# A change to a kernel

A Trainium2 kernel in raw Bass for eight cores. Each change is traced through the code before it is run; then its result is given, and at the end why.

## The inputs

From the reference program:

~~~python
kernel_name = 'mk_seq_preln_d1_jaxref_1024_be196f'
def setup_inputs(seed: int = 0):
    np.random.seed(seed)
    _w = jnp.asarray
    def _L0_attn_setup():
        import jax, jax.numpy as jnp
        import numpy as np
        B, T, E = (2, 2048, 1024)
        H, DH = (16, 64)
        DKV = 256
        DR = 32
        def _rope(x):
            d = x.shape[-1]
            t = x.shape[-2]
            half = d // 2
            inv = 1.0 / 10000.0 ** (jnp.arange(half, dtype=jnp.float32) / half)
            ang = jnp.arange(t, dtype=jnp.float32)[:, None] * inv[None, :]
            cos, sin = (jnp.cos(ang), jnp.sin(ang))
            x1, x2 = (x[..., :half], x[..., half:])
            return jnp.concatenate([x1 * cos - x2 * sin, x2 * cos + x1 * sin], axis=-1)
        key = jax.random.key(seed)
        ks = jax.random.split(key, 9)
        s = 0.02
        return {'x': jax.random.normal(ks[0], (B, T, E), dtype=jnp.float32), 'Wq': jax.random.normal(ks[1], (E, H * DH), dtype=jnp.float32) * s, 'Wqr': jax.random.normal(ks[2], (E, H * DR), dtype=jnp.float32) * s, 'Wkr': jax.random.normal(ks[3], (E, DR), dtype=jnp.float32) * s, 'Wkvd': jax.random.normal(ks[4], (E, DKV), dtype=jnp.float32) * s, 'Wku': jax.random.normal(ks[5], (DKV, H * DH), dtype=jnp.float32) * s, 'Wvu': jax.random.normal(ks[6], (DKV, H * DH), dtype=jnp.float32) * s, 'Wo': jax.random.normal(ks[7], (E, E), dtype=jnp.float32) * s, 'lobo_log': jnp.zeros((H,), dtype=jnp.float32)}
    _L0_attn_in = _L0_attn_setup()
    def _L0_ffn_setup():
        import jax, jax.numpy as jnp
        import numpy as np
        HIDDEN = 1024
        INNER = 4096
        def _weight_quant(w):
            scale = 1.0 / jnp.clip(jnp.mean(jnp.abs(w)), 1e-05)
            wq = jnp.clip(jnp.round(w * scale), -1.0, 1.0) / scale
            return w + jax.lax.stop_gradient(wq - w)
        def _act_quant(x):
            scale = 127.0 / jnp.clip(jnp.max(jnp.abs(x), axis=-1, keepdims=True), 1e-05)
            xq = jnp.clip(jnp.round(x * scale), -128.0, 127.0) / scale
            return x + jax.lax.stop_gradient(xq - x)
        def _bitlinear(x, w):
            return jnp.einsum('bsi,oi->bso', _act_quant(x), _weight_quant(w))
        key = jax.random.key(seed)
        k0, k1, k2, k3 = jax.random.split(key, 4)
        x = jax.random.normal(k0, (4, 2048, HIDDEN), dtype=jnp.float32)
        w_gate = jax.random.normal(k1, (INNER, HIDDEN), dtype=jnp.float32) / np.sqrt(HIDDEN)
        w_up = jax.random.normal(k2, (INNER, HIDDEN), dtype=jnp.float32) / np.sqrt(HIDDEN)
        w_down = jax.random.normal(k3, (HIDDEN, INNER), dtype=jnp.float32) / np.sqrt(INNER)
        return {'x': x, 'w_gate': w_gate, 'w_up': w_up, 'w_down': w_down}
    _L0_ffn_in = _L0_ffn_setup()
    _d = {
        "L0_attn_x": _L0_attn_in["x"],
        "L0_attn_Wq": _L0_attn_in["Wq"],
        "L0_attn_Wqr": _L0_attn_in["Wqr"],
        "L0_attn_Wkr": _L0_attn_in["Wkr"],
        "L0_attn_Wkvd": _L0_attn_in["Wkvd"],
        "L0_attn_Wku": _L0_attn_in["Wku"],
        "L0_attn_Wvu": _L0_attn_in["Wvu"],
        "L0_attn_Wo": _L0_attn_in["Wo"],
        "L0_attn_lobo_log": _L0_attn_in["lobo_log"],
        "L0_ffn_w_gate": _L0_ffn_in["w_gate"],
        "L0_ffn_w_up": _L0_ffn_in["w_up"],
        "L0_ffn_w_down": _L0_ffn_in["w_down"],
    }
    _x0 = _d["L0_attn_x"]
    _d["L0_attn_x"] = jax.random.normal(jax.random.fold_in(jax.random.key(seed), 1), (16, 2048, 1024), dtype=_x0.dtype)
    del _x0
    return _d
~~~

## The kernel

This version passes the check below. Parts that the changes do not touch are left out, as marked.

~~~python
import math
from contextlib import ExitStack
import numpy as np
import ml_dtypes
import concourse.bass as bass
import concourse.mybir as mybir
from concourse.bass_utils import run_bass_kernel_spmd
F32 = mybir.dt.float32
BF16 = mybir.dt.bfloat16
FP8 = mybir.dt.float8e4
AF = mybir.ActivationFunctionType
ALU = mybir.AluOpType
AX = mybir.AxisListType
NCORE = 8
SEQ = 2
T = 2048
E = 1024
H, DH, DR, DKV = 16, 64, 32, 256
INNER = 4096
NST = 16
NTILE = SEQ * NST
NPAIR = H // 2
# ... lines 23 to 25 left out
MAGIC = 1.5 * 2.0 ** 23
def host_constants():
# ... lines 28 to 35 left out
    ang = np.arange(T, dtype=np.float64)[None, :] * inv[:, None]
    cos = np.concatenate([np.cos(ang), np.cos(ang)], axis=0)
    sin = np.concatenate([-np.sin(ang), np.sin(ang)], axis=0)
    c["c_tabq"] = np.concatenate(
        [np.full((DH, T), SCALE), cos * SCALE, sin * SCALE],
        axis=0).astype(np.float32)
    c["c_tabk"] = np.concatenate(
        [np.tile(cos, (4, 1)), np.tile(sin, (4, 1))],
        axis=1).astype(np.float32)
    return c
def build_program():
# ... lines 47 to 50 left out
    def din(name, shape, dtype):
        d[name] = nc.dram_tensor(name, shape, dtype, kind="ExternalInput").ap()
    def dscr(name, shape, dtype):
        return nc.dram_tensor(name, shape, dtype, kind="Internal").ap()
# ... lines 55 to 62 left out
    din("wgT", [E, INNER], F32)
    din("wuT", [E, INNER], F32)
    din("wdT", [INNER, E], F32)
# ... lines 66 to 68 left out
    din("c_tabq", [128, T], F32)
    din("c_tabk", [128, 2 * T], F32)
    out_d = nc.dram_tensor("out", [SEQ, T, E], F32, kind="ExternalOutput").ap()
    attnT_scr = dscr("attnT_scr", [SEQ, NPAIR, 128, T], BF16)
    w8_scr = dscr("w8_scr", [3, 128, 32768], FP8)
    wo_scr = dscr("wo_scr", [128, 8 * E], BF16)
    def sb(name, shape, dtype, scope=ctx):
        return scope.enter_context(nc.sbuf_tensor(name, shape, dtype))
    def pst(name, shape, dtype, scope=ctx):
        return scope.enter_context(nc.psum_tensor(name, shape, dtype))
    def sem(name):
        return ctx.enter_context(nc.semaphore(name))
    def sems(name, n):
        return [sem("%s%d" % (name, b)) for b in range(n)]
    def need(eng, s, n):
        if n > 0:
            eng.wait_ge(s, n)
    class Own:
        def __init__(self, name):
            self.s = sem(name)
            self.n = 0
        def count(self, inst):
            self.n += 1
            return inst.then_inc(self.s, 1)
        def settle(self, eng):
            if self.n:
                eng.wait_ge(self.s, self.n)
    vown = Own("vector_done")
    gown = Own("gpsimd_done")
    c_ident = sb("sb_c_ident", [128, 128], BF16)
    c_mask = sb("sb_c_mask", [128, 128], BF16)
    c_onesf = sb("sb_c_onesf", [128, 128], F32)
# ... lines 101 to 107 stand in the diff
    const_in = sem("const_in")
    lobo_exp = sem("lobo_exp")
    with nc.Block() as blk:
        @blk.sync
        def _(sync):
            for name, buf in (("c_ident", c_ident), ("c_mask", c_mask),
                              ("c_onesf", c_onesf), ("lobo4", lb4)):
                sync.dma_start(out=buf[:], in_=d[name]).then_inc(const_in, 16)
            sync.wait_ge(const_in, 16 * 4)
        @blk.scalar
        def _(scalar):
            scalar.wait_ge(const_in, 16 * 4)
            scalar.activation(out=c4[:], in_=lb4[:],
                              func=AF.Exp).then_inc(lobo_exp, 1)
        @blk.vector
        def _(vector):
            vown.count(vector.memset(epsc[:], EPS))
    att = ExitStack()
    hT = sb("hT", [128, 8 * T], BF16, att)
    V = sb("V", [128, NST * E], BF16, att)
    latT = sb("latT", [128, 2 * T], BF16, att)
# ... lines 129 to 132 left out
    wq32 = sb("wq32", [128, 8 * 256], F32, att)
    wqb = [sb("wqb%d" % b, [128, 8 * 256], BF16, att) for b in range(2)]
    QT = [[sb("QT%d%d" % (b, h), [128, T], BF16, att) for h in range(2)]
          for b in range(2)]
    KT = [[sb("KT%d%d" % (b, h), [128, T], BF16, att) for h in range(2)]
          for b in range(2)]
    tabq = sb("tabq", [128, T], F32, att)
    S = pst("S", [128, 4096], F32, att)
    hT3 = hT[:].rearrange("p (k t) -> p k t", k=8)
    latT3 = latT[:].rearrange("p (k t) -> p k t", k=2)
    a_x_in, a_st, a_std, a_h = (sems("a_x_in", 3), sem("a_stats"),
                                sem("a_std"), sem("a_h"))
    a_hT = sems("a_hT", 2)
    a_w_in, a_w = sems("a_w_in", 6), sem("a_w_bf16")
    a_wo_in, a_wo, a_wo_out = sems("a_wo_in", 2), sem("a_wo"), sems(
        "a_wo_out", 2)
    a_tab, a_kr_out = sem("a_tab_in"), sem("a_kr_out")
    a_lat_ps, a_lat = sem("a_lat_ps"), sem("a_lat")
    a_kr_ps, a_kr, a_krd = sem("a_kr_ps"), sem("a_kr_read"), sem("a_kr_done")
    a_v_ps, a_v = sem("a_v_ps"), sem("a_v")
    q_ps, q_ev = sem("q_ps"), sem("q_evicted")
    k_ps, k_ev = sem("k_ps"), sem("k_evicted")
    wq_in, wq_bf = sem("wq_in"), sem("wq_bf16")
    w_row, w_sum, w_mean = sem("w_row"), sem("w_sum"), sem("w_mean")
    def q_matmuls(tensor, ps, P, hd, c):
        for k in range(8):
            a = 256 * k + 128 * hd
            mm = tensor.matmul(
# ... lines 161 to 164 left out
    def k_matmuls(tensor, ps, p, hd, c):
        for k in range(2):
            a = E * k + 64 * (2 * p + hd)
            mm = tensor.matmul(
# ... lines 169 to 172 left out
    def q_evict(vector, ps, P, hd, c):
        vector.tensor_tensor(QT[P % 2][hd][:, 512 * c:512 * (c + 1)],
                             ps[:, 0:512], tabq[:, 512 * c:512 * (c + 1)],
                             ALU.mult).then_inc(q_ev, 1)
# ... lines 177 to 179 left out
    def load_wq(sync, P):
        p = P % NPAIR
        sync.dma_start(
            out=wq32[:].rearrange("p (k n) -> p k n", k=8),
            in_=d["wqp"].rearrange("(k p) n -> p k n", p=128)[
                :, :, 256 * p:256 * (p + 1)]).then_inc(wq_in, 16)
    def stage_prologue(s):
        sc = ExitStack()
# ... lines 188 to 202 left out
        with nc.Block() as blk:
            @blk.sync
            def _(sync):
# ... lines 206 to 227 left out
                for i in range(NST):
# ... lines 229 to 236 left out
                    if i == 4:
                        sync.wait_ge(wq_bf, P0 + 1)
# ... lines 239 to 256 left out
            def _(gpsimd):
                if s == 0:
                    for b, (src, dst) in enumerate(
# ... lines 260 to 262 left out
                        gpsimd.tensor_copy(out=dst[:],
                                           in_=src[:]).then_inc(a_w, 1)
                for x in range(2):
                    gpsimd.wait_ge(wq_in, 16 * (P0 + x + 1))
                    gpsimd.tensor_copy(out=wqb[x][:],
                                       in_=wq32[:]).then_inc(wq_bf, 1)
# ... lines 269 to 276 left out
            def _(vector):
# ... lines 278 to 292 left out
                def hidden(i):
# ... lines 294 to 299 left out
                    vector.tensor_scalar(
                        out=hb[i % 2][:], in0=xb[i % 3][:],
                        scalar1=mv[:, 2 * i:2 * i + 1],
                        scalar2=rs[:, i:i + 1], op0=ALU.subtract,
                        op1=ALU.mult).then_inc(a_h, 1)
                def rope(c):
# ... lines 306 to 309 left out
                    vown.count(vector.tensor_tensor(
                        kra[64:128, :], S[64:128, 1024:1536],
                        tabk[64:128, 512 * c:512 * (c + 1)], ALU.mult))
                    vector.tensor_tensor(
                        krb[64:128, :], S[64:128, 1536:2048],
                        tabk[64:128, T + 512 * c:T + 512 * (c + 1)],
                        ALU.mult).then_inc(a_kr, 1)
                    vown.settle(vector)
                    vector.wait_ge(a_kr, g + 1)
                    vector.tensor_tensor(
                        KT[0][0][64:128, 512 * c:512 * (c + 1)],
                        kra[64:128, :], krb[64:128, :],
                        ALU.add).then_inc(a_krd, 1)
                    vector.wait_ge(a_krd, g + 1)
                    for b, h in ((0, 1), (1, 0), (1, 1)):
                        vown.count(vector.tensor_copy(
# ... lines 326 to 328 left out
                for i in range(1, NST):
# ... lines 330 to 333 left out
                hidden(NST - 1)
                for c in (2, 3):
                    rope(c)
                if s == 0:
                    vector.wait_ge(a_tab, 16)
                for m in range(8):
                    c, hd = divmod(m, 2)
# ... lines 341 to 351 stand in the diff
                        scalar1=1.0 / (INNER * E), scalar2=EPS, op0=ALU.mult,
                        op1=ALU.max))
                    vown.settle(vector)
                    vector.reciprocal(sw[:, 0:3], mw[:, 0:3]).then_inc(
                        w_mean, 1)
            @blk.scalar
            def _(scalar):
                def roots(c):
                    for i in range(4 * c, 4 * c + 4):
                        scalar.wait_ge(a_st, NST * s + i + 1)
# ... lines 362 to 365 left out
                def evict(c):
                    g = 4 * s + c
                    scalar.wait_ge(a_lat_ps, g + 1)
                    scalar.copy(
                        out=latT3[:, :, 512 * c:512 * (c + 1)],
                        in_=S[:, 0:1024].rearrange("p (k t) -> p k t", k=2)
                    ).then_inc(a_lat, 1)
                    for i in range(4 * c, 4 * c + 4):
                        scalar.wait_ge(a_v_ps, NST * s + i + 1)
                        scalar.copy(out=V[:, E * i:E * (i + 1)],
                                    in_=S[:, 2048:3072]).then_inc(a_v, 1)
# ... lines 377 to 386 left out
                for m in range(8):
                    c, hd = divmod(m, 2)
# ... lines 389 to 391 left out
            def _(tensor):
                for c in range(4):
# ... lines 394 to 399 left out
                    for m in range(2):
                        for k in range(8):
                            mm = tensor.matmul(
# ... lines 403 to 408 left out
                    mm.then_inc(a_lat_ps, 1)
                    need(tensor, a_kr, g)
                    for m in range(2):
                        for k in range(8):
                            mm = tensor.matmul(
# ... lines 414 to 417 left out
                                rhs=hT[:, T * k + 512 * c:
                                       T * k + 512 * (c + 1)],
                                start=(k == 0), stop=(k == 7))
                    mm.then_inc(a_kr_ps, 1)
                    tensor.wait_ge(a_lat, g + 1)
                    for i in range(4 * c, 4 * c + 4):
                        need(tensor, a_v, NST * s + i)
                        for k in range(2):
                            for n in range(2):
                                mm = tensor.matmul(
                                    out=S[:, 2048 + 512 * n:
                                          2048 + 512 * (n + 1)],
                                    lhsT=latT[:, T * k + 128 * i:
                                              T * k + 128 * i + 128],
# ... lines 432 to 434 left out
                        mm.then_inc(a_v_ps, 1)
                tensor.wait_ge(wq_bf, P0 + 1)
                for m in range(8):
                    c, hd = divmod(m, 2)
                    need(tensor, k_ev, 8 * P0 + m)
                    k_matmuls(tensor, S[:, 3072:3584], 0, hd,
                              c).then_inc(k_ps, 1)
                    need(tensor, q_ev, 8 * P0 + m)
                    q_matmuls(tensor, S[:, 3584:4096], P0, hd, c).then_inc(
                        q_ps, 1)
                if s == 1:
                    tensor.wait_ge(w_row, 3)
                    tensor.matmul(out=S[:, 0:3], lhsT=c_onesf[:],
                                  rhs=prow[:, 0:3], start=True,
                                  stop=True).then_inc(w_sum, 1)
        sc.close()
    NG = 64
    class Unit:
        pass
# ... lines 454 to 461 stand in the diff
            if Gl < NG:
# ... lines 463 to 469 stand in the diff
                    npiece += 1
                    u.pieces.append((ring, col, min(1024, u.ki - col),
                                     hold[ring], npiece))
                    hold[ring] = (("exp", npiece),)
# ... lines 474 to 488 stand in the diff
    pv_ps = sem("pv_ps")
# ... lines 490 to 591 stand in the diff
                    for b in range(3):
                        sync.wait_ge(t_out[b], 16 * 32)
            @blk.tensor
            def _(tensor):
                def hold_for(waits):
                    for name, n in waits:
                        tensor.wait_ge(released[name], n)
                def scores(u):
                    q = QT[u.P % 2][u.hd]
                    kt = KT[u.P % 2][u.hd]
                    for slot, col, w, waits, k in u.pieces:
                        hold_for(waits)
                        o = 1024 * slot
                        for b in range(0, w, 512):
                            ww = min(512, w - b)
                            end = col + b + ww == u.ki
                            mm = tensor.matmul(
                                out=S[:, o + b:o + b + ww],
                                lhsT=q[:, 128 * u.i:128 * u.i + 128],
                                rhs=kt[:, col + b:col + b + ww],
                                start=True, stop=not end)
                        if end:
                            mm = tensor.matmul(
                                out=S[:, o + w - 128:o + w], lhsT=c_ident[:],
                                rhs=c_mask[:], start=False, stop=True)
# ... lines 617 to 634 stand in the diff
                        for part, src in enumerate((hi, lo)):
                            mm = tensor.matmul(
                                out=S[:, o + 128 * r:o + 128 * r + 128],
                                lhsT=src[Gl % 2][:, 128 * r:128 * r + 128],
# ... lines 639 to 645 stand in the diff
                            u = unit(Gl, n4)
                            if u.n == 0:
# ... lines 648 to 654 stand in the diff
                            slot, waits = kq_slot[m]
                            tensor.wait_ge(wq_bf, P + 1)
                            hold_for(waits)
                            o = 1024 * slot
                            k_matmuls(tensor, S[:, o:o + 512], P % NPAIR, hd,
# ... lines 660 to 746 stand in the diff
                            u = unit(Gl, n4)
                            U = 32 * u.P + u.n
                            scalar.wait_ge(s_nm, U + 1)
# ... lines 750 to 803 stand in the diff
                        h3 = hi[b][:].rearrange("p (u c) -> p u c", u=4)
                        l3 = lo[b][:].rearrange("p (u c) -> p u c", u=4)
                        gown.count(gpsimd.tensor_copy(out=h3, in_=rb))
# ... lines 807 to 832 stand in the diff
        stage_attention(s)
    att.close()
    ffn = ExitStack()
    f_w_in, f_wo_in = sems("f_w_in", 12), sem("f_wo_in")
    f_at_in, f_x_in = sems("f_at_in", 2), sems("f_x_in", 2)
    f_o_ps, f_x2, f_h2 = sem("f_o_ps"), sem("f_x2"), sem("f_h2")
    f_xq, f_xqT = sem("f_xq"), sems("f_xqT", 2)
    f_g_ps, f_u_ps, f_d_ps = sem("f_g_ps"), sem("f_u_ps"), sem("f_d_ps")
    f_gate, f_gup, f_q, f_gT = (sem("f_gate"), sem("f_gup"), sem("f_gupq"),
                                sem("f_gT"))
    f_o, f_out = sem("f_o"), sems("f_out", 2)
    f_var, f_std = sem("f_var"), sem("f_std")
# ... lines 845 to 869 left out
    with nc.Block() as blk:
# ... lines 871 to 932 left out
        def _(tensor):
            def project(t):
                tensor.wait_ge(f_at_in[t % 2], 16 * (t // 2 + 1))
                need(tensor, f_x2, t)
                for k in range(8):
                    for n in range(2):
                        mm = tensor.matmul(
# ... lines 940 to 943 left out
                mm.then_inc(f_o_ps, 1)
            tensor.wait_ge(f_wo_in, 16)
            project(0)
            for t in range(NTILE + 1):
                if t < NTILE:
                    tensor.wait_ge(f_xqT[t % 2], 16 * (t // 2 + 1))
                    for Q in range(4):
                        u = 4 * t + Q
                        for x, ps, wsb, free, done in (
# ... lines 953 to 957 left out
                            for k in range(8):
                                for n in range(2):
                                    a = INNER * k + 1024 * Q + 512 * n
                                    mm = tensor.matmul(
# ... lines 962 to 966 left out
                            mm.then_inc(done, 1)
                        if Q == 1 and t + 1 < NTILE:
                            project(t + 1)
                if t > 0:
# ... lines 971 to 975 left out
                    for k in range(32):
                        for n in range(2):
                            a = E * k + 512 * n
                            mm = tensor.matmul(
# ... lines 980 to 983 left out
                    mm.then_inc(f_d_ps, 1)
# ... lines 985 to 1003 left out
        def _(vector):
            def hidden(t):
# ... lines 1006 to 1008 left out
                vector.tensor_tensor(x2t[:], psO[:], xb[t % 2][:],
                                     ALU.add).then_inc(f_x2, 1)
# ... lines 1011 to 1048 left out
                vector.tensor_scalar(
                    out=xq[:], in0=h2[:], scalar1=MAGIC, scalar2=None,
                    op0=ALU.subtract).then_inc(f_xq, 1)
            def product(t, Q):
# ... lines 1053 to 1057 left out
                vector.tensor_tensor(gup[:, q4], psU[:], gates[u % 2][:],
                                     ALU.mult).then_inc(f_gup, 1)
# ... lines 1060 to 1063 left out
            def rounding(t):
# ... lines 1065 to 1082 left out
                for Q in range(4):
# ... lines 1084 to 1088 left out
                    vector.tensor_scalar(
                        out=gupq[:, q4], in0=gup[:, q4], scalar1=MAGIC,
                        scalar2=None, op0=ALU.subtract).then_inc(f_q, 1)
            def output(t):
# ... lines 1093 to 1095 left out
                vector.scalar_tensor_tensor(
                    out=osb[t % 2][:], in0=psD[:], scalar=fd[:, t:t + 1],
                    in1=x2[t % 3][:], op0=ALU.mult, op1=ALU.add).then_inc(
# ... lines 1099 to 1150 left out
~~~

## The check

Each version is built for the chip and then run in the instruction-level simulator with its race detector on. The run must end, and the outputs must be finite and agree with the reference within bounds. A version can fail by a data race, a semaphore race, a deadlock, NaN or inf, wrong values, a read of memory that it has not written, or a refusal by the build. The simulator fills memory that was never written with NaN and refuses most reads of bytes that still belong to an earlier tile.

## Change 1, to the kernel above

~~~diff
--- before.py
+++ after.py
@@ -101,7 +101,6 @@
     c4 = sb("c4", [128, 32], F32)
     lb4 = sb("lb4", [128, 32], F32)
     epsc = sb("epsc", [128, 1], F32)
-    accb = sb("accb", [128, 48], F32)
     prow = sb("prow", [128, 4], F32)
     mw = sb("mw", [128, 4], F32)
     sw = sb("sw", [128, 4], F32)
@@ -341,11 +340,6 @@
                     vector.wait_ge(q_ps, 8 * P0 + m + 1)
                     q_evict(vector, S[:, 3584:4096], P0, hd, c)
                 if s == 1:
-                    for wi in range(3):
-                        vector.tensor_reduce(
-                            out=prow[:, wi:wi + 1],
-                            in_=accb[:, 16 * wi:16 * wi + 16], axis=AX.X,
-                            op=ALU.add).then_inc(w_row, 1)
                     vector.wait_ge(w_sum, 1)
                     vown.count(vector.tensor_scalar(
                         out=mw[:, 0:3], in0=S[:, 0:3],
@@ -454,8 +448,8 @@
     units, kq_slot, pv_slot = [], {}, {}
     ring = 0
     npiece = 0
-    for Gg in range(SEQ * NG + SEQ):
-        sq, Gl = divmod(Gg, NG + 1)
+    for Gg in range(SEQ * (NG + 2)):
+        sq, Gl = divmod(Gg, NG + 2)
         if Gl == 0:
             hold = [(), (), (), ()]
         for n4 in range(4):
@@ -463,7 +457,8 @@
                 u = Unit()
                 u.P = NPAIR * sq + Gl // 8
                 u.n = 4 * (Gl % 8) + n4
-                u.i, u.hd = u.n // 2, u.n % 2
+                u.hd, u.r = n4 // 2, 1 - n4 % 2
+                u.i = 15 - Gl % 8 if u.r else Gl % 8
                 u.ki = 128 * (u.i + 1)
                 u.pieces = []
                 for col in range(0, u.ki, 1024):
@@ -474,15 +469,15 @@
                     ring = (ring + 1) % 4
                 u.last = npiece
                 units.append(u)
-            if n4 == 1 and Gl < NG - 8:
+            if n4 == 1 and Gl >= 2:
+                g = NG * sq + Gl - 2
+                pv_slot[g] = (ring, hold[ring])
+                hold[ring] = (("at", g + 1),)
+                ring = (ring + 1) % 4
+            if n4 == 3 and Gl < NG - 8:
                 m = 8 * (NPAIR * sq + Gl // 8 + 1) + Gl % 8
                 kq_slot[m] = (ring, hold[ring])
                 hold[ring] = (("q", m + 1), ("k", m + 1))
-                ring = (ring + 1) % 4
-            if n4 == 3 and Gl >= 1:
-                g = NG * sq + Gl - 1
-                pv_slot[g] = (ring, hold[ring])
-                hold[ring] = (("at", g + 1),)
                 ring = (ring + 1) % 4
     s_ps, s_nm, s_exp = sem("scores_ps"), sem("s_negmax"), sem("s_exp")
     p_T = sems("p_transposed", 4)
@@ -490,102 +485,91 @@
     d_sum, d_rec, d_hl = sem("den_sum"), sem("den_rec"), sem("den_hilo")
     r_ps, r_sb = sem("r_ps"), sem("r_sb")
     at_sb, at_out = sem("at_sb"), sems("at_out", 2)
-    w_in, w_abs = sems("w_abs_in", 2), sem("w_abs")
+    w_in, w_abs = sems("w_abs_in", 4), sem("w_abs")
     t_in, t_c, t_q, t_out = (sems("t_in", 4), sem("t_c"), sem("t_q"),
                              sems("t_out", 3))
     released = {"exp": s_exp, "q": q_ev, "k": k_ev, "at": at_sb}
     def weight_piece(c):
-        wi, k = divmod(c, 16)
-        w3 = d[("wgT", "wuT", "wdT")[wi]].rearrange("(k p) n -> p k n", p=128)
-        if wi == 2:
-            return w3[:, 2 * k:2 * k + 2, :]
-        return w3[:, k // 2:k // 2 + 1, 2048 * (k % 2):2048 * (k % 2 + 1)]
-    def ternary_count(Gl):
-        return (0, 1, 1, 1, 2, 2, 2, 3)[Gl % 8] if Gl < NG else 0
+        wi, a = divmod(c, 32)
+        w = d[("wgT", "wuT", "wdT")[wi]]
+        k, off = divmod(1024 * a, w.shape[1])
+        return w.rearrange("(k p) n -> p k n", p=128)[:, k, off:off + 1024]
+    def pieces_of(Gl):
+        a = 3 * (Gl // 2) + Gl % 2
+        return range(a, a + 1 + Gl % 2) if 0 <= Gl < NG else range(0)
     def stage_attention(s):
         sc = ExitStack()
-        Pb = [sb("P%d_%d" % (s, b), [128, T], BF16, sc) for b in range(4)]
-        PT = [[sb("PT%d_%d%d" % (s, b, h), [128, NST * 256], BF16, sc)
+        Pb = [sb("P%d_%d" % (s, b), [128, 1024 if b % 2 else T], BF16, sc)
+              for b in range(4)]
+        PT = [[sb("PT%d_%d%d" % (s, b, h), [128, 24 * 128], BF16, sc)
                for h in range(2)] for b in range(2)]
-        PT4 = [[PT[b][h][:].rearrange("p (r j q) -> p r j q", r=2, q=128)
-                for h in range(2)] for b in range(2)]
         nm = sb("nm%d" % s, [128, 8], F32, sc)
         nmt = sb("nmt%d" % s, [128, 4], F32, sc)
-        den = [sb("den%d_%d" % (s, b), [128, 8], F32, sc) for b in range(2)]
+        den = [sb("den%d_%d" % (s, b), [128, 6], F32, sc) for b in range(2)]
         dsum = [sb("dsum%d_%d" % (s, b), [128, 4], F32, sc) for b in range(2)]
         rec = [sb("rec%d_%d" % (s, b), [128, 4], F32, sc) for b in range(2)]
         hi = [sb("hi%d_%d" % (s, b), [128, 256], BF16, sc) for b in range(2)]
         lo = [sb("lo%d_%d" % (s, b), [128, 256], BF16, sc) for b in range(2)]
         Rs = sb("Rs%d" % s, [128, 256], F32, sc)
         atb = [sb("atb%d_%d" % (s, b), [128, 256], BF16, sc) for b in range(2)]
+        wr = [sb("wr%d_%d" % (s, b), [128, 1024], F32, sc) for b in range(4)]
         if s == 0:
-            wst = [sb("wst%d" % b, [128, 2048], F32, sc) for b in range(2)]
+            acc = sb("wacc", [128, 1024], F32, sc)
         else:
-            wr = [sb("wr%d" % b, [128, 1024], F32, sc) for b in range(4)]
             w8 = [sb("w8o%d" % b, [128, 1024], FP8, sc) for b in range(3)]
         def unit(Gl, n4):
             return units[32 * NPAIR * s + 4 * Gl + n4]
         with nc.Block() as blk:
             @blk.sync
             def _(sync):
-                stat = 0
-                tl = ts = 0
+                def load_weights(Gl):
+                    for c in pieces_of(Gl):
+                        if s == 0:
+                            need(sync, w_abs, c - 3)
+                        else:
+                            need(sync, t_q, c - 3)
+                        sync.dma_start(
+                            out=wr[c % 4][:], in_=weight_piece(c)).then_inc(
+                                (w_in if s == 0 else t_in)[c % 4], 16)
+                load_weights(0)
                 for Gl in range(NG + 2):
                     Gg = NG * s + Gl
                     for n4 in range(4):
                         if Gl < NG:
                             u = unit(Gl, n4)
                             sync.wait_ge(s_exp, u.last)
-                            if n4 < 2:
+                            if n4 == 0:
                                 need(sync, pv_ps, Gg - 1)
-                            r = n4 // 2
+                            o = 1024 * u.r
                             sync.dma_start_transpose(
-                                out=PT4[Gl % 2][u.hd][:, r, 0:u.i + 1, :],
+                                out=PT[Gl % 2][u.hd][:, o:o + u.ki].rearrange(
+                                    "p (j q) -> p j q", q=128),
                                 in_=Pb[n4][:, 0:u.ki]).then_inc(p_T[n4], 16)
                         if n4 == 0 and Gl % 8 == 1 and Gl < NG - 16:
                             P = NPAIR * s + Gl // 8 + 2
                             sync.wait_ge(wq_bf, P)
                             load_wq(sync, P)
-                        if n4 == 1 and Gl >= 2:
+                        if n4 == 2 and Gl >= 2:
                             p, g = divmod(Gl - 2, 8)
                             sync.wait_ge(at_sb, Gg - 1)
                             sync.dma_start(
-                                out=attnT_scr[s, p, :,
-                                              256 * g:256 * (g + 1)],
-                                in_=atb[Gl % 2][:]).then_inc(
-                                    at_out[Gl % 2], 16)
-                        if s == 0 and n4 == 3 and Gl < NG and Gl % 8 >= 2:
-                            need(sync, w_abs, stat - 1)
-                            sync.dma_start(
-                                out=wst[stat % 2][:].rearrange(
-                                    "p (k n) -> p k n",
-                                    k=(2 if stat >= 32 else 1)),
-                                in_=weight_piece(stat)).then_inc(
-                                    w_in[stat % 2], 16)
-                            stat += 1
-                        if s == 1 and n4 == 0:
-                            for x in range(ternary_count(Gl)):
-                                wi, a = divmod(tl, 32)
-                                src = d[("wgT", "wuT", "wdT")[wi]]
-                                k0, off = divmod(1024 * a, src.shape[1])
-                                need(sync, t_q, tl - 3)
-                                sync.dma_start(
-                                    out=wr[tl % 4][:],
-                                    in_=src.rearrange(
-                                        "(k p) n -> p k n", p=128)[
-                                            :, k0, off:off + 1024]).then_inc(
-                                                t_in[tl % 4], 16)
-                                tl += 1
-                        if s == 1 and n4 == 3 and Gl >= 1:
-                            for x in range(ternary_count(Gl - 1)):
-                                wi, a = divmod(ts, 32)
-                                sync.wait_ge(t_q, ts + 1)
+                                out=attnT_scr[s, p].rearrange(
+                                    "p (i q) -> p i q", q=128)[
+                                        :, g:16 - g:15 - 2 * g, :],
+                                in_=atb[Gl % 2][:].rearrange(
+                                    "p (r q) -> p r q", r=2)).then_inc(
+                                        at_out[Gl % 2], 16)
+                        if n4 == 2:
+                            load_weights(Gl + 1)
+                        if s == 1 and n4 == 3:
+                            for c in pieces_of(Gl - 1):
+                                wi, a = divmod(c, 32)
+                                sync.wait_ge(t_q, c + 1)
                                 sync.dma_start(
                                     out=w8_scr[wi, :, 1024 * a:
                                                1024 * (a + 1)],
-                                    in_=w8[ts % 3][:]).then_inc(
-                                        t_out[ts % 3], 16)
-                                ts += 1
+                                    in_=w8[c % 3][:]).then_inc(
+                                        t_out[c % 3], 16)
                 for b in range(2):
                     sync.wait_ge(at_out[b], 16 * (NG // 2) * (s + 1))
                 if s == 1:
@@ -617,18 +601,28 @@
                         mm.then_inc(s_ps, 1)
                 def pv(Gl, o):
                     p, g = divmod(Gl, 8)
-                    J = 2 * g + 2
-                    for j in range(J):
-                        r0 = 1 if j == J - 1 else 0
+                    for j in range(16 - g):
                         for hd in range(2):
                             a = E * j + 64 * (2 * p + hd)
-                            mm = tensor.matmul(
-                                out=S[64 * hd:64 * hd + 64,
-                                      o + 128 * r0:o + 256].rearrange(
-                                          "p (r q) -> p r q", q=128),
-                                lhsT=V[:, a:a + 64],
-                                rhs=PT4[Gl % 2][hd][:, r0:2, j, :],
-                                start=(j == 0), stop=(j == J - 1))
+                            pt = PT[Gl % 2][hd]
+                            if j <= g:
+                                mm = tensor.matmul(
+                                    out=S[64 * hd:64 * hd + 64,
+                                          o:o + 256].rearrange(
+                                              "p (r q) -> p r q", q=128),
+                                    lhsT=V[:, a:a + 64],
+                                    rhs=pt[:, 0:2048].rearrange(
+                                        "p (r j q) -> p r j q", r=2,
+                                        q=128)[:, :, j, :],
+                                    start=(j == 0), stop=False)
+                            else:
+                                mm = tensor.matmul(
+                                    out=S[64 * hd:64 * hd + 64,
+                                          o + 128:o + 256],
+                                    lhsT=V[:, a:a + 64],
+                                    rhs=pt[:, 1024 + 128 * j:
+                                           1152 + 128 * j],
+                                    start=False, stop=(j == 15 - g))
                     mm.then_inc(pv_ps, 1)
                 def reciprocals(Gl, o):
                     for r in range(2):
@@ -639,7 +633,7 @@
                                 rhs=c_ident[:], start=(part == 0),
                                 stop=(part == 1))
                     mm.then_inc(r_ps, 1)
-                for Gl in range(NG + 1):
+                for Gl in range(NG + 2):
                     Gg = NG * s + Gl
                     for n4 in range(4):
                         if Gl < NG:
@@ -648,7 +642,15 @@
                                 tensor.wait_ge(q_ev, 8 * (u.P + 1))
                                 tensor.wait_ge(k_ev, 8 * (u.P + 1))
                             scores(u)
-                        if n4 == 1 and Gl < NG - 8:
+                        if n4 == 1 and Gl >= 2:
+                            slot, waits = pv_slot[Gg - 2]
+                            hold_for(waits)
+                            tensor.wait_ge(d_hl, Gg - 1)
+                            reciprocals(Gl - 2, 1024 * slot + 512)
+                            for b in range(4):
+                                tensor.wait_ge(p_T[b], 16 * (Gg - 1))
+                            pv(Gl - 2, 1024 * slot)
+                        if n4 == 3 and Gl < NG - 8:
                             P = NPAIR * s + Gl // 8 + 1
                             m = 8 * P + Gl % 8
                             c, hd = divmod(Gl % 8, 2)
@@ -660,87 +662,83 @@
                                       c).then_inc(k_ps, 1)
                             q_matmuls(tensor, S[:, o + 512:o + 1024], P, hd,
                                       c).then_inc(q_ps, 1)
-                        if n4 == 3 and Gl >= 1:
-                            slot, waits = pv_slot[Gg - 1]
-                            for b in range(4):
-                                tensor.wait_ge(p_T[b], 16 * Gg)
-                            hold_for(waits)
-                            pv(Gl - 1, 1024 * slot)
-                            tensor.wait_ge(d_hl, Gg)
-                            reciprocals(Gl - 1, 1024 * slot + 512)
             @blk.vector
             def _(vector):
-                tq = 0
+                def maximum(u):
+                    U = 32 * u.P + u.n
+                    col = nm[:, U % 8:U % 8 + 1]
+                    if len(u.pieces) == 1:
+                        o = 1024 * u.pieces[0][0]
+                        vector.wait_ge(s_ps, u.last)
+                        vector.tensor_reduce(
+                            out=col, in_=S[:, o:o + u.ki], axis=AX.X,
+                            op=ALU.max, negate=True).then_inc(s_nm, 1)
+                        return
+                    h = 2 * u.hd
+                    need(vector, s_nm, U - 1)
+                    for x, (slot, c0, w, waits, k) in enumerate(u.pieces):
+                        o = 1024 * slot
+                        vector.wait_ge(s_ps, k)
+                        vown.count(vector.tensor_reduce(
+                            out=nmt[:, h + x:h + x + 1], in_=S[:, o:o + w],
+                            axis=AX.X, op=ALU.max, negate=True))
+                    vown.settle(vector)
+                    vector.tensor_tensor(col, nmt[:, h:h + 1],
+                                         nmt[:, h + 1:h + 2],
+                                         ALU.min).then_inc(s_nm, 1)
+                def ternary(c):
+                    vector.wait_ge(t_c, c + 1)
+                    need(vector, t_out[c % 3], 16 * (c // 3))
+                    vector.tensor_scalar(
+                        out=w8[c % 3][:], in0=wr[c % 4][:], scalar1=-1.0,
+                        scalar2=None, op0=ALU.max,
+                        saturate=False).then_inc(t_q, 1)
                 for Gl in range(NG + 2):
                     Gg = NG * s + Gl
                     for n4 in range(4):
                         if Gl < NG:
-                            u = unit(Gl, n4)
-                            U = 32 * u.P + u.n
-                            col = nm[:, U % 8:U % 8 + 1]
-                            if len(u.pieces) == 1:
-                                o = 1024 * u.pieces[0][0]
-                                vector.wait_ge(s_ps, u.last)
-                                vector.tensor_reduce(
-                                    out=col, in_=S[:, o:o + u.ki], axis=AX.X,
-                                    op=ALU.max, negate=True).then_inc(s_nm, 1)
-                            else:
-                                h = 2 * (U % 2)
-                                need(vector, s_nm, U - 1)
-                                for x, (slot, c0, w, waits, k) in enumerate(
-                                        u.pieces):
-                                    o = 1024 * slot
-                                    vector.wait_ge(s_ps, k)
-                                    vown.count(vector.tensor_reduce(
-                                        out=nmt[:, h + x:h + x + 1],
-                                        in_=S[:, o:o + w],
-                                        axis=AX.X, op=ALU.max, negate=True))
-                                vown.settle(vector)
-                                vector.tensor_tensor(
-                                    col, nmt[:, h:h + 1],
-                                    nmt[:, h + 1:h + 2],
-                                    ALU.min).then_inc(s_nm, 1)
-                        if n4 == 0 and Gl >= 2:
+                            maximum(unit(Gl, n4))
+                        if n4 == 1 and Gl >= 2:
                             b = Gl % 2
                             o = 1024 * pv_slot[Gg - 2][0]
                             vector.wait_ge(r_sb, Gg - 1)
+                            vector.wait_ge(pv_ps, Gg - 1)
                             need(vector, at_out[b], 16 * ((Gg - 2) // 2))
                             vector.tensor_tensor(
                                 atb[b][:], S[:, o:o + 256], Rs[:],
                                 ALU.mult).then_inc(at_sb, 1)
-                        if n4 == 1 and Gl < NG - 8:
+                        if n4 == 1 and 1 <= Gl <= NG:
+                            b = (Gl - 1) % 2
+                            vector.wait_ge(d_sum, Gg)
+                            vector.reciprocal(rec[b][:],
+                                              dsum[b][:]).then_inc(d_rec, 1)
+                        if s == 1 and n4 % 2 == 1:
+                            for c in pieces_of(Gl - 1)[n4 // 2:n4 // 2 + 1]:
+                                ternary(c)
+                        if s == 0 and n4 == 3 and Gl in (22, 43, 64):
+                            wi = Gl // 21 - 1
+                            vector.wait_ge(w_abs, 32 * (wi + 1))
+                            vector.tensor_reduce(
+                                out=prow[:, wi:wi + 1], in_=acc[:], axis=AX.X,
+                                op=ALU.add).then_inc(w_row, 1)
+                        if n4 == 3 and Gl < NG - 8:
                             P = NPAIR * s + Gl // 8 + 1
                             m = 8 * P + Gl % 8
                             c, hd = divmod(Gl % 8, 2)
                             o = 1024 * kq_slot[m][0] + 512
                             vector.wait_ge(q_ps, m + 1)
                             q_evict(vector, S[:, o:o + 512], P, hd, c)
-                        if n4 == 1 and 1 <= Gl <= NG:
-                            b = (Gl - 1) % 2
-                            vector.wait_ge(d_sum, Gg)
-                            vector.reciprocal(rec[b][:],
-                                              dsum[b][:]).then_inc(d_rec, 1)
-                        if s == 1 and n4 == 2 and Gl >= 1:
-                            for x in range(ternary_count(Gl - 1)):
-                                vector.wait_ge(t_c, tq + 1)
-                                need(vector, t_out[tq % 3], 16 * (tq // 3))
-                                vector.tensor_scalar(
-                                    out=w8[tq % 3][:], in0=wr[tq % 4][:],
-                                    scalar1=-1.0, scalar2=None, op0=ALU.max,
-                                    saturate=False).then_inc(t_q, 1)
-                                tq += 1
             @blk.scalar
             def _(scalar):
-                stat = 0
                 if s == 0:
                     scalar.wait_ge(lobo_exp, 1)
-                for Gl in range(NG + 1):
+                for Gl in range(NG + 2):
                     Gg = NG * s + Gl
                     for n4 in range(4):
-                        if n4 == 3 and Gl >= 1:
-                            o = 1024 * pv_slot[Gg - 1][0] + 512
-                            scalar.wait_ge(r_ps, Gg)
-                            need(scalar, at_sb, Gg - 1)
+                        if n4 == 0 and Gl >= 2:
+                            o = 1024 * pv_slot[Gg - 2][0] + 512
+                            scalar.wait_ge(r_ps, Gg - 1)
+                            need(scalar, at_sb, Gg - 2)
                             scalar.copy(out=Rs[:],
                                         in_=S[:, o:o + 256]).then_inc(r_sb, 1)
                         if Gl < NG:
@@ -750,54 +748,79 @@
                             need(scalar, p_T[n4], 16 * (U // 4))
                             for x, (slot, c0, w, waits, k) in enumerate(
                                     u.pieces):
+                                a = 4 + u.hd if x else 2 * u.r + u.hd
                                 scalar.activation(
                                     out=Pb[n4][:, c0:c0 + w],
                                     in_=S[:, 1024 * slot:1024 * slot + w],
                                     func=AF.Exp,
                                     bias=nm[:, U % 8:U % 8 + 1],
-                                    accum_out=den[Gl % 2][
-                                        :, 4 * x + n4:4 * x + n4 + 1]
+                                    accum_out=den[Gl % 2][:, a:a + 1]
                                 ).then_inc(s_exp, 1)
-                        if n4 == 1 and Gl < NG - 8:
+                        if n4 == 3 and Gl < NG - 8:
                             P = NPAIR * s + Gl // 8 + 1
                             m = 8 * P + Gl % 8
                             c, hd = divmod(Gl % 8, 2)
                             o = 1024 * kq_slot[m][0]
                             scalar.wait_ge(k_ps, m + 1)
                             k_evict(scalar, S[:, o:o + 512], P, hd, c)
-                        if s == 0 and n4 == 3 and Gl >= 1 \
-                                and (Gl - 1) % 8 >= 2:
-                            scalar.wait_ge(w_in[stat % 2],
-                                           16 * (stat // 2 + 1))
-                            scalar.activation(
-                                out=wst[stat % 2][:], in_=wst[stat % 2][:],
-                                func=AF.Abs,
-                                accum_out=accb[:, stat:stat + 1]).then_inc(
-                                    w_abs, 1)
-                            stat += 1
             @blk.gpsimd
             def _(gpsimd):
-                tq = 0
                 if s == 1:
                     gpsimd.wait_ge(w_mean, 1)
+                def magnitudes(c):
+                    wi, a = divmod(c, 32)
+                    w = wr[c % 4]
+                    gpsimd.wait_ge(w_in[c % 4], 16 * (c // 4 + 1))
+                    if a == 0:
+                        need(gpsimd, w_row, wi)
+                        gpsimd.tensor_scalar(
+                            out=acc[:], in0=w[:], scalar1=0.0, scalar2=None,
+                            op0=ALU.abs_max).then_inc(w_abs, 1)
+                        return
+                    gown.count(gpsimd.tensor_scalar(
+                        out=w[:], in0=w[:], scalar1=0.0, scalar2=None,
+                        op0=ALU.abs_max))
+                    gown.settle(gpsimd)
+                    gpsimd.wait_ge(w_abs, c)
+                    gpsimd.tensor_tensor(acc[:], acc[:], w[:],
+                                         ALU.add).then_inc(w_abs, 1)
+                def rounded(c):
+                    wi = c // 32
+                    w = wr[c % 4]
+                    gpsimd.wait_ge(t_in[c % 4], 16 * (c // 4 + 1))
+                    gown.count(gpsimd.tensor_scalar(
+                        out=w[:], in0=w[:], scalar1=sw[:, wi:wi + 1],
+                        scalar2=MAGIC, op0=ALU.mult, op1=ALU.add))
+                    gown.settle(gpsimd)
+                    gpsimd.tensor_scalar(
+                        out=w[:], in0=w[:], scalar1=MAGIC, scalar2=1.0,
+                        op0=ALU.subtract, op1=ALU.min).then_inc(t_c, 1)
                 for Gl in range(NG + 1):
                     Gg = NG * s + Gl
+                    b = (Gl - 1) % 2
                     if Gl >= 1:
-                        b = (Gl - 1) % 2
-                        p, g = divmod(Gl - 1, 8)
-                        u = unit(Gl - 1, 3)
-                        gpsimd.wait_ge(s_exp, u.last)
+                        p = (Gl - 1) // 8
+                        gpsimd.wait_ge(s_exp, unit(Gl - 1, 3).last)
                         need(gpsimd, d_rec, Gg - 2)
-                        if g >= 4:
-                            gown.count(gpsimd.tensor_tensor(
-                                dsum[b][:], den[b][:, 0:4], den[b][:, 4:8],
-                                ALU.add))
-                            gown.settle(gpsimd)
+                        gown.count(gpsimd.tensor_tensor(
+                            dsum[b][:], den[b][:, 0:4],
+                            c4[:, 4 * p:4 * p + 4], ALU.add))
+                        gown.settle(gpsimd)
                         gpsimd.tensor_tensor(
-                            dsum[b][:],
-                            dsum[b][:] if g >= 4 else den[b][:, 0:4],
-                            c4[:, 4 * p:4 * p + 4], ALU.add).then_inc(
-                                d_sum, 1)
+                            dsum[b][:, 2:4], dsum[b][:, 2:4], den[b][:, 4:6],
+                            ALU.add).then_inc(d_sum, 1)
+                    if Gl % 8 == 2 and Gl < NG - 16:
+                        P = NPAIR * s + Gl // 8 + 2
+                        gpsimd.wait_ge(wq_in, 16 * (P + 1))
+                        need(gpsimd, q_ps, 8 * (P - 1))
+                        gpsimd.tensor_copy(out=wqb[P % 2][:],
+                                           in_=wq32[:]).then_inc(wq_bf, 1)
+                    for c in pieces_of(Gl):
+                        if s == 0:
+                            magnitudes(c)
+                        else:
+                            rounded(c)
+                    if Gl >= 1:
                         gpsimd.wait_ge(d_rec, Gg)
                         need(gpsimd, r_ps, Gg - 2)
                         rb = rec[b][:].unsqueeze(2).to_broadcast([128, 4, 64])
@@ -807,26 +830,6 @@
                         gown.settle(gpsimd)
                         gpsimd.tensor_tensor(l3, rb, h3,
                                              ALU.subtract).then_inc(d_hl, 1)
-                    if Gl % 8 == 2 and Gl < NG - 16:
-                        P = NPAIR * s + Gl // 8 + 2
-                        gpsimd.wait_ge(wq_in, 16 * (P + 1))
-                        need(gpsimd, q_ps, 8 * (P - 1))
-                        gpsimd.tensor_copy(out=wqb[P % 2][:],
-                                           in_=wq32[:]).then_inc(wq_bf, 1)
-                    if s == 1:
-                        for x in range(ternary_count(Gl)):
-                            wi = tq // 32
-                            w = wr[tq % 4]
-                            gpsimd.wait_ge(t_in[tq % 4], 16 * (tq // 4 + 1))
-                            gown.count(gpsimd.tensor_scalar(
-                                out=w[:], in0=w[:], scalar1=sw[:, wi:wi + 1],
-                                scalar2=MAGIC, op0=ALU.mult, op1=ALU.add))
-                            gown.settle(gpsimd)
-                            gpsimd.tensor_scalar(
-                                out=w[:], in0=w[:], scalar1=MAGIC,
-                                scalar2=1.0, op0=ALU.subtract,
-                                op1=ALU.min).then_inc(t_c, 1)
-                            tq += 1
         sc.close()
     for s in range(SEQ):
         stage_prologue(s)
~~~

### Trace

1. Hunks in order.
   - `accb` is removed, with its three `w_row` reductions in the stage-1 prologue.
   - The PSUM ring generator gives each stage NG+2 trips. `pv_slot` moves to n4 = 1 with lag 2, and `kq_slot` moves to n4 = 3.
   - Units get `hd = n4 // 2`, `r = 1 - n4 % 2`, and `i` = 15-g or g.
   - `w_in` grows to four semaphores. `weight_piece` yields 96 pieces of 1024 columns, spread by `pieces_of`.
   - `Pb`, `PT` and `den` are resized, `PT4` and `wst` go, `wr` is in both stages, and `acc` is new.
   - Sync gets a load prefetch, a strided attnT store and w8 stores spread by `pieces_of`.
   - Tensor: `pv` is rewritten, and `reciprocals` comes before it.
   - Vector gets `maximum`, `ternary` and the new `w_row` reductions.
   - Scalar moves the Rs copy to n4 = 0 and drops the Abs pass.
   - GpSimd gets `magnitudes` and `rounded`, with the weight pieces placed between `d_sum` and `d_hl`.

2. Shapes. Do the resized buffers hold their data? n4 = 0 and 2 have r = 1 and ki = 128*(16-g), from 1152 to 2048, which fits `Pb` of T columns. n4 = 1 and 3 have ki = 128*(g+1), at most 1024. In `PT`, r = 0 fills 0:1024 and r = 1 starts at 1024 and ends at or below 3072 = 24*128. In `pv`, j <= g reads 128j and 1024+128j. A larger j reads `1024 + 128 * j`, whose last end is 3072 at j = 15. All of it lies inside what the transposes wrote. Per partition, stage 0 loses 4 KiB in `Pb` and 8 KiB in `PT`, swaps `wst` (16 KiB) for `wr` (16 KiB), and adds 4 KiB for `acc`, so the total falls.

3. PSUM accumulation in `pv`. Could one group's start clear another's bits? Each head writes 64 partitions, so two quadrants of its own. The Trainium skill's PSUM page says a first matmul clears its bank over the quadrants it writes, so the heads are independent. j = 0 covers all 256 columns, and later j add to a subset. `reciprocals` uses o+512, the next bank. Its second r starts after the first r's group has finished, and cleared bits leave the data in place. No fault.

4. Denominator columns. `a = 4 + u.hd if x else 2 * u.r + u.hd`. Every r = 1 unit has two pieces and every r = 0 unit has one. So `den[:, 4:6]` belongs to r = 1, heads 0 and 1, and is added to `dsum[b][:, 2:4]` after `gown.settle`. Column order 2r+hd matches `hi` sliced at 128*r with 64 columns per head. The store slice `g:16 - g:15 - 2 * g` selects g and 15-g (7 and 8 at g = 7), in the order r = 0, r = 1. Consistent.

5. Reuse of `rec`. Vector rewrites `rec[b]` at Gl; GpSimd last read it for group Gl-3. Is that ordered? Vector's earlier wait in the same trip, `r_sb, Gg - 1`, follows `r_ps` Gg-1, which follows `d_hl` Gg-1, and that is later than group Gl-3's `lo`. Ordered.

6. Ring. From Gl = 2 to 55 the slots in a trip are A,B (n4 = 0), C (n4 = 1), D (pv), A,B (n4 = 2), C (n4 = 3), D (kq). `pv` waits for the previous trip's q and k evictions, which vector and scalar do at n4 = 3 of Gl-1. kq waits for `at` Gl-1, which vector does at n4 = 1 of the same trip. There is no cycle inside an ordinary trip, provided `d_hl` Gg-1 arrives.

7. Prefetch. `pieces_of(0)` = {0}, `pieces_of(1)` = {1,2}, `pieces_of(2)` = {3}, and `pieces_of(63)` = {94,95}, so there are 96 pieces. At sync trip 2k, n4 = 2, the load of c = 3k+2 waits `w_abs` >= 3k-1. Piece 3k-2 supplies that, in GpSimd trip 2k-1. In stage 1 the matching `t_q` comes from vector trip 2k, n4 = 1, before sync needs it. The w8 buffer c % 3 was stored at least one trip earlier. These counts close.

8. The accumulator handover in stage 0. `magnitudes(c)` with a = 0 runs `need(gpsimd, w_row, wi)`. With `accb`'s reductions gone, the only printed `w_row` increments are vector's, under `n4 == 3 and Gl in (22, 43, 64)`. Does GpSimd reach c = 32 before it has supplied what vector needs to arrive at trip 22, n4 = 3?
   - `pieces_of(21)`: a = 3*10 + 1 = 31, range(31, 33), so pieces 31 and 32. Piece 32 has wi = 1, a = 0.
   - GpSimd trip 21 does `d_sum` (to 21), then piece 31 (`w_abs` to 32), then stops at `w_row` >= 1. Its `hi`/`lo` work and the 21st `d_hl` come after the loop `for c in pieces_of(Gl)`.
   - `d_hl` therefore stands at 20, since each trip from 1 on adds one.

9. Can vector reach its reduction? In trip 21 it needs `d_hl` only to 20 through the chain, and its reciprocal needs `d_sum` >= 21, which is present. It enters trip 22. At n4 = 1 there, Gg = 22, it executes `vector.wait_ge(r_sb, Gg - 1)`, which is 21.
   - The 21st `r_sb` is scalar's copy at Gl = 22, n4 = 0, behind `scalar.wait_ge(r_ps, Gg - 1)`, 21.
   - The 21st `r_ps` is tensor's at Gl = 22, n4 = 1, behind `tensor.wait_ge(d_hl, Gg - 1)`, 21.
   - `d_hl` 21 is GpSimd's, behind `w_row` 1, which is vector's at trip 22, n4 = 3, behind its n4 = 1.
   The cycle is vector, scalar, tensor, GpSimd, vector. The reduction's own condition, `w_abs` >= 32, is already met; vector cannot get to it. Scalar even stops before `exp` of unit (22, 0), so vector's `d_sum` 22 for the next reciprocal would not come either.

10. Could the cycle be broken by an omitted line? The deciding bodies of the stage_attention block are printed. `w_row` is created once. Omitted prologue parts of stage 0 all run before this block, and the removed increments ran under `s == 1`; an unseen stage-0 increment of `w_row` would also upset the count of 3 that tensor waits for. So nothing printed supplies it.

11. The second handover, for comparison: c = 64 lies in `pieces_of(43)` = {64, 65}. Vector reduces at trip 43, n4 = 3, and its n4 = 1 waits there need `d_hl` only to 42, which GpSimd trip 42 gave. That handover works. Only the first is a trip late, because piece 32 falls in trip 21 while the reduction stands in trip 22.

12. Other places. In `magnitudes`, the in-place abs settles before the add, and `w_abs` >= c orders successive adds to `acc`. `wr[c % 4]` is reloaded only after `w_abs` c-3, when piece c-4 is done. `nmt` at `2 * u.hd` is shared by n4 = 0 and 1, but only r = 1 units use it, and `s_nm` U-1 covers the bias from two units before. Whether the builder accepts `abs_max` on GpSimd is not stated by the Trainium skill; the operands are fp32 in SBUF, which that engine can reach.

13. Weighing. No earlier race or illegal operand was found. The cycle in steps 8 and 9 depends only on program order and counts, so every schedule meets it in stage 0 at trip 21 on GpSimd and trip 22 elsewhere. Forecast: the run stops with engines waiting on each other. The remaining doubt is a refusal by the build or a race reported sooner.

Verdict before the run: it deadlocks (chance of passing: 3 in 100).

### Result

The version was refused by the build.

~~~text
AssertionError: tensor_scalar on nc.gpsimd: op0=abs_max and op1=bypass must each be one of bypass, add, subtract, mult, max, min, is_equal, is_gt, is_ge, is_le, is_lt, the Pool engine's TENSOR_SCALAR op set (neuron-cc: NCC_IXCG966 "Instruction engine check failed (Pool)"; a bit-vector op pair is a Vector-engine-only form there, NCC_IBIR766). not_equal and the bit-vector ops run on nc.vector.tensor_scalar; divide, pow, mod and abs_max on neither engine's tensor_scalar
  line 836, in build_program: stage_attention(s)
  line 766, in stage_attention: @blk.gpsimd
  line 820, in _: magnitudes(c)
  line 776, in magnitudes: gpsimd.tensor_scalar(
~~~

## Trying a fix

The message refuses `op0=abs_max` with `op1=bypass` in the first `gpsimd.tensor_scalar` of `magnitudes` (line 776): the Pool set lists neither `abs_max` nor any other absolute value. The change set it off by moving the magnitudes to GpSimd; its second `abs_max`, for a > 0, has the same fault. A repair must form the magnitude from listed operators and stay on GpSimd, since `nc.vector.tensor_scalar` refuses `abs_max` too. With t = max(w, 0) * 2, t - w is w for w >= 0 and -w below, exactly; it needs one scratch buffer, guarded between pieces. Behind the refusal stands the cycle of trace steps 8 to 11: GpSimd trip 21 holds piece 32 for `w_row` 1, before `d_hl` 21, while vector raises `w_row` in trip 22 behind `r_sb` 21. That reduction belongs in trip 21, as 43 does for piece 64.

~~~diff
--- before.py
+++ after.py
@@ -516,4 +516,5 @@
         if s == 0:
             acc = sb("wacc", [128, 1024], F32, sc)
+            wpos = sb("wpos", [128, 1024], F32, sc)
         else:
             w8 = [sb("w8o%d" % b, [128, 1024], FP8, sc) for b in range(3)]
@@ -716,5 +717,5 @@
                             for c in pieces_of(Gl - 1)[n4 // 2:n4 // 2 + 1]:
                                 ternary(c)
-                        if s == 0 and n4 == 3 and Gl in (22, 43, 64):
+                        if s == 0 and n4 == 3 and Gl in (21, 43, 64):
                             wi = Gl // 21 - 1
                             vector.wait_ge(w_abs, 32 * (wi + 1))
@@ -772,15 +773,17 @@
                     w = wr[c % 4]
                     gpsimd.wait_ge(w_in[c % 4], 16 * (c // 4 + 1))
+                    need(gpsimd, w_abs, c)
+                    gown.count(gpsimd.tensor_scalar(
+                        out=wpos[:], in0=w[:], scalar1=0.0, scalar2=2.0,
+                        op0=ALU.max, op1=ALU.mult))
+                    gown.settle(gpsimd)
                     if a == 0:
                         need(gpsimd, w_row, wi)
-                        gpsimd.tensor_scalar(
-                            out=acc[:], in0=w[:], scalar1=0.0, scalar2=None,
-                            op0=ALU.abs_max).then_inc(w_abs, 1)
+                        gpsimd.tensor_tensor(acc[:], wpos[:], w[:],
+                                             ALU.subtract).then_inc(w_abs, 1)
                         return
-                    gown.count(gpsimd.tensor_scalar(
-                        out=w[:], in0=w[:], scalar1=0.0, scalar2=None,
-                        op0=ALU.abs_max))
+                    gown.count(gpsimd.tensor_tensor(
+                        w[:], wpos[:], w[:], ALU.subtract))
                     gown.settle(gpsimd)
-                    gpsimd.wait_ge(w_abs, c)
                     gpsimd.tensor_tensor(acc[:], acc[:], w[:],
                                          ALU.add).then_inc(w_abs, 1)
~~~

Every operator now used is in the message's list or already used by this engine. Waiting for `w_abs` c before writing `wpos` covers the previous piece's reads and its write of `acc`. The buffer adds 4 KiB, against a fall of 8 KiB in stage 0. In trip 21 vector needs only `d_hl` 20, and GpSimd reaches `w_abs` 32 before it stops, so the handover closes. The remaining risk is a fault elsewhere in the large change, never yet simulated. Chance of passing: 77 in 100.

The patched version passed the check.

The run confirms that the patched version builds and passes; it was not run on a chip. The patch cures the refusal and keeps the magnitudes on GpSimd, at the price of a buffer of 4 KiB per partition and one more operation per piece. No run tested trip 21 alone, so the cycle stays a recount. The "stay on GpSimd, since" in the text before the patch does not follow: the message lets `nc.vector.tensor_scalar` take bit-vector operations, which can clear a sign bit.

## Why change 1 failed

The build decides this case: an operation that the engine's `tensor_scalar` set does not hold is refused while the program is built, before any semaphore count matters. The rule comes from the message. Before the change the magnitudes were an `AF.Abs` activation on ScalarE.

The second rule concerns the handover of `acc`. The engine that frees a buffer must reach the release without needing anything that the waiting engine gives only after its wait. Before the change each piece had its own column of `accb`, and the sums were taken in the stage-1 prologue, so no engine waited for one during attention.

On a chip. The build refuses this version, so no program exists and nothing reaches a chip.

The trace in hindsight. Step 12 went wrong. It came to `abs_max` on GpSimd, left open whether the builder accepts it, and went on after checking only dtype and memory. Step 13 then said that no illegal operand was found, kept a refusal by the build only as a remaining doubt, and forecast a run that stops with engines waiting. That forecast was false, since no run took place. The other printed GpSimd operations are copy, add, subtract, mult and min, so `abs_max` is new to this engine in this change. That should have ranked first.

The cycle in steps 8 and 9 recounts correctly, but the failing version never reached it. Step 9's last sentence gives a wrong reason. `d_sum` 22 needs `exp` of unit (21, 3), not of unit (22, 0), and it does not come because GpSimd is stopped in trip 21. The patched version does not have it: the reduction stands in trip 21, where vector needs `d_hl` only to 20. Step 11's second handover and step 7's load counts also hold.

To carry over. When a change moves arithmetic to GpSimd, check each `tensor_scalar` operation against the Pool engine's set named in the message, not only its dtype and memory. Do this before tracing semaphores, because a refusal by the build precedes any run.
